# A change to a kernel

A Trainium2 kernel in Tile. Each change is traced through the code before it is run; then its result is given, and at the end why.

## The inputs

From the reference program:

~~~python
kernel_name = 'mk_adj_resnorm_d4_adj_256_d8f031'
~~~

The reference program's inputs, by name, type and shape:

~~~text
x: float32 [32, 512, 256]
adj: float32 [32, 512, 512]
L0_gnn_eps: float32 [1]
L0_gnn_W1: float32 [256, 512]
L0_gnn_b1: float32 [512]
L0_gnn_W2: float32 [512, 256]
L0_gnn_b2: float32 [256]
L1_gnn_W: float32 [256, 256]
L1_gnn_b: float32 [256]
L1_gnn_alpha: float32 []
L2_gnn_W_rel: float32 [256, 256]
L2_gnn_b_rel: float32 [256]
L2_gnn_W_root: float32 [256, 256]
L2_gnn_ln_gamma: float32 [256]
L2_gnn_ln_beta: float32 [256]
L3_gnn_epsilon: float32 []
L3_gnn_W1: float32 [256, 1024]
L3_gnn_b1: float32 [1024]
L3_gnn_rms_weight: float32 [1024]
L3_gnn_W2: float32 [1024, 256]
L3_gnn_b2: float32 [256]
~~~

## The kernel

This version passes the check below.

~~~python
from contextlib import ExitStack
from dataclasses import dataclass, field
from itertools import cycle
import concourse.bass as bass
import concourse.tile as tile
from concourse import mybir
from concourse.masks import make_identity
from concourse._compat import with_exitstack
F32 = mybir.dt.float32
AF = mybir.ActivationFunctionType
ALU = mybir.AluOpType
P = 128
Q = 32
LN_EPS = 1e-5
RMS_EPS = 1e-6
def span(ap):
    n = 1
    for d in ap.shape[1:]:
        n *= d
    return n
def in_psum(x):
    return isinstance(x, Part) and x.room.pool.psum
def matmul_time(n):
    return (0.223 if n <= 128 else 0.003 + n * 0.00167), 0.163
def flip_time(n):
    return 0.001 + n * 0.00085, 0.163
def vector_time(n):
    return 0.06 + n * 0.00106, 0.085
def columns_time(n):
    return 0.12 + n * 0.00106, 0.085
def stats_time(n):
    return 0.095 + n * 0.00092, 0.082
def scalar_time(n, columns):
    return 0.035 + n * 0.00089 + columns * 0.113, 0.105
def total_time(n, columns):
    return 0.187 + n * 0.00089 + columns * 0.1, 0.1
def gpsimd_time(n):
    return 0.15 + n * 0.0024, 0.05
def power_time(n):
    return 0.37 + n * 0.158, 0.04
ISSUE, ADVANCE, AFTER, LANES = 0.45, 1.5, 0.35, 8
def wire_time(kbytes):
    return kbytes / 385
HAND = dict(tensor=0.25, vector=0.13, scalar=0.13, gpsimd=0.18, sync=0.2)
SOON = 0.03
YIELD = 0.8
RULES = [(50, 2, last, near) for last in (12, 20) for near in (0, 0.5, 1)]
class Pool:
    def __init__(self, tiles, grain, spare, psum):
        self.tiles, self.grain, self.spare, self.psum = tiles, grain, spare, psum
        self.clear()
    def clear(self):
        self.rooms = [None] * len(self.tiles)
    def free(self):
        return sorted(
            (0.0 if r is None else r.until, i)
            for i, r in enumerate(self.rooms)
            if r is None or not r.left
        )
class Room:
    def __init__(self, pool):
        self.pool = pool
        self.uses = 0
        self.clear()
    def clear(self):
        self.index = None
        self.left = self.uses
        self.until = 0.0
class Part:
    def __init__(self, room, model=None, steps=()):
        self.room, self.steps = room, steps
        self.model = room.pool.tiles[0] if model is None else model
        self.shape = self.model.shape
    def then(self, step):
        return Part(self.room, step(self.model), (*self.steps, step))
    def __getitem__(self, i):
        return self.then(lambda v: v[i])
    def shaped(self, *shape):
        n = 1
        for d in shape:
            n *= d
        names = "abcd"[: len(shape)]
        kw = dict(zip(names, shape))
        return self.then(
            lambda v: v[:, 0:n].rearrange(f"p ({' '.join(names)}) -> p {' '.join(names)}", **kw)
        )
    def strided(self, offset, *dims):
        return self.then(
            lambda v: bass.AP(
                tensor=v.tensor, offset=v.offset + offset, ap=[list(v.ap[0]), *map(list, dims)]
            )
        )
    def spread(self, *shape):
        return self.then(lambda v: v.to_broadcast(list(shape)))
    def place(self):
        v = self.room.pool.tiles[self.room.index]
        for step in self.steps:
            v = step(v)
        return v
@dataclass
class Op:
    graph: int
    rank: tuple
    ways: dict
    port: set
    yields: bool
    kbytes: float
    rooms: list = field(default_factory=list)
    behind: int = 0
    then: list = field(default_factory=list)
    start: float = 0.0
    way: str = ""
class Plan:
    def __init__(self, nc, flight):
        self.nc = nc
        self.flight = flight
        self.ops = []
        self.graph = 0
        self.writer, self.readers = {}, {}
    def grains(self, x):
        part = isinstance(x, Part)
        key, ap = (x.room, x.model) if part else (x.tensor.name, x)
        grain = x.room.pool.grain if part else P
        starts = [ap.offset % ap.ap[0][0]]
        dims = list(ap.ap)[1:]
        for step, n in dims[:-1]:
            starts = [s + step * i for s in starts for i in range(n)] if step else starts
        step, n = dims[-1]
        return {
            (key, g)
            for s in starts
            for g in range(s // grain, (s + step * (n - 1)) // grain + 1)
        }
    def add(self, ways, out, ins, ordered=None, port=(), kbytes=0):
        me = len(self.ops)
        op = Op(self.graph, (self.graph, me), ways, port, "scalar" in ways, kbytes)
        self.ops.append(op)
        before, results = set(), set()
        writes = self.grains(out) if out is not None else set()
        if ordered is not None:
            writes = writes | {(ordered, "order")}
        reads = set().union(*(self.grains(x) for x in ins)) if ins else set()
        for g in reads:
            if g in self.writer:
                results.add(self.writer[g])
        for g in reads - writes:
            self.readers.setdefault(g, []).append(me)
        for g in writes:
            if g in self.writer:
                before.add(self.writer[g])
            before.update(self.readers.pop(g, ()))
            self.writer[g] = me
        before = (before | results) - {me}
        for i in before:
            self.ops[i].then.append((me, i in results))
        op.behind = len(before)
        for x in (out, *ins):
            if isinstance(x, Part) and x.room not in op.rooms:
                op.rooms.append(x.room)
                x.room.uses += 1
    def do(self, out, *ways, ordered=None, scrap=None):
        ins = []
        port = set()
        for e, method, _, args, kw in ways:
            tiles = [x for x in (*args, *kw.values()) if isinstance(x, (bass.AP, Part))]
            ins += tiles
            if e == "gpsimd" and kw.get("op") != ALU.pow or e == "vector" and not (
                method.startswith("bn_") or any(in_psum(x) for x in tiles)
            ):
                port.add(e)
        def issue(engine, method, args, kw):
            def put(x):
                return x.place() if isinstance(x, Part) else x
            kw = {k: put(x) for k, x in kw.items()}
            if scrap is not None:
                kw["accum_out"] = put(out)
            to = put(out) if scrap is None else scrap
            getattr(getattr(self.nc, engine), method)(to, *(put(x) for x in args), **kw)
        self.add(
            {
                e: (times, lambda e=e, m=method, args=args, kw=kw: issue(e, m, args, kw))
                for e, method, times, args, kw in ways
            },
            out, ins, ordered, port,
        )
    def move(self, out, src, kbytes, inward=True):
        def issue():
            self.nc.sync.dma_start(*(x.place() if isinstance(x, Part) else x for x in (out, src)))
        self.add(
            {"sync": ((ISSUE, ADVANCE + wire_time(kbytes) + AFTER), issue)},
            out if inward else None, [src] if isinstance(src, Part) else [], kbytes=kbytes,
        )
    def needs(self, pace, near):
        work, need = {}, []
        for op in self.ops:
            t = op.ways.get("tensor")
            need.append(work.get(op.graph, 0.0) * pace if t else 1e3)
            if t:
                work[op.graph] = work.get(op.graph, 0.0) + t[0][0]
        between = [20.0] * len(self.ops)
        for i in range(len(self.ops) - 1, -1, -1):
            op = self.ops[i]
            cost = min(sum(w[0]) for w in op.ways.values()) + 0.1
            for n, _ in op.then:
                if self.ops[n].graph == op.graph:
                    need[i] = min(need[i], need[n] - cost)
                    step = 0.0 if "tensor" in self.ops[n].ways else between[n] + cost
                    between[i] = min(between[i], step)
        return [
            t if "tensor" in op.ways else t + near * b
            for op, t, b in zip(self.ops, need, between)
        ]
    def best(self):
        rule = min(RULES, key=lambda rule: self.order(*rule)[0])
        return self.order(*rule)[1]
    def order(self, period, pace, last, near):
        final = max(op.graph for op in self.ops) - self.flight + 1
        rank = [
            (min(op.graph, final) * period + max(op.graph - final, 0) * last + need, i)
            for i, (op, need) in enumerate(zip(self.ops, self.needs(pace, near)))
        ]
        behind = [op.behind for op in self.ops]
        ready = [dict.fromkeys(op.ways, 0.0) for op in self.ops]
        left = {}
        for op in self.ops:
            left[op.graph] = left.get(op.graph, 0) + 1
            for r in op.rooms:
                r.clear()
                r.pool.clear()
        free = dict.fromkeys(("tensor", "vector", "scalar", "gpsimd", "sync"), 0.0)
        oldest, port, wire, lanes = 0, 0.0, 0.0, [0.0] * LANES
        can_start = {i for i, n in enumerate(behind) if not n}
        done = []
        while can_start:
            while oldest in left and not left[oldest]:
                oldest += 1
            room_at = {}
            def rooms_free(op):
                count = {}
                for r in op.rooms:
                    if r.index is None:
                        count[r.pool] = count.get(r.pool, 0) + 1
                at = 0.0
                for pool, n in count.items():
                    if pool not in room_at:
                        room_at[pool] = pool.free()
                    n += pool.spare[min(op.graph - oldest, len(pool.spare) - 1)]
                    if op.graph - oldest >= self.flight or n > len(room_at[pool]):
                        return None
                    at = max(at, room_at[pool][n - 1][0])
                return at
            best = {}
            for i in can_start:
                op = self.ops[i]
                wait = rooms_free(op)
                if wait is None:
                    continue
                if op.kbytes:
                    wait = max(wait, lanes[0])
                at = {
                    e: max(free[e], wait, ready[i][e], port if e in op.port else 0.0)
                    for e in op.ways
                }
                way = min(at, key=lambda e: at[e] + sum(op.ways[e][0]) + (YIELD if op.yields and e == "vector" else 0.0))
                best.setdefault(way, []).append((at[way], rank[i], i))
            if not best:
                return 1e12, None
            t, engine = min((min(c)[0], e) for e, c in best.items())
            soon = t + (1e-6 if engine == "tensor" else SOON)
            _, t, i = min((r, s, i) for s, r, i in best[engine] if s <= soon)
            op = self.ops[i]
            op.start, op.way = t, engine
            busy, tail = op.ways[engine][0]
            free[engine] = t + busy
            end = t + busy + tail
            if op.kbytes:
                wire = max(wire, t + ADVANCE) + wire_time(op.kbytes)
                end = wire + AFTER
                lanes = [*lanes[1:], end]
            if engine in op.port:
                port = end
            for r in op.rooms:
                if r.index is None:
                    r.index = r.pool.free()[0][1]
                    r.pool.rooms[r.index] = r
                r.left -= 1
                r.until = max(r.until, end + 0.1)
            left[op.graph] -= 1
            for n, result in op.then:
                behind[n] -= 1
                for e in ready[n]:
                    if e != engine or e != "tensor" and result:
                        ready[n][e] = max(ready[n][e], end + HAND[e])
                if not behind[n]:
                    can_start.add(n)
            can_start.remove(i)
            done.append(op)
        return max(op.start for op in done), done
@with_exitstack
def tile_gnn_stack(ctx: ExitStack, tc: tile.TileContext, a: dict, out: bass.AP):
    nc = tc.nc
    B, N, D = a["x"].shape
    NC = N // P
    DC = D // P
    HID0 = a["L0_gnn_W1"].shape[1]
    HID3 = a["L3_gnn_W1"].shape[1]
    FC0 = HID0 // P
    FC3 = HID3 // P
    HC = NC // 2
    TH = N // 2
    FH = FC3 // 2
    FLIGHT, ROOMS, SMALL = 4, 36, 12
    const = ctx.enter_context(tc.tile_pool(name="const", bufs=1))
    work = ctx.enter_context(tc.tile_pool(name="work", bufs=1))
    psum = ctx.enter_context(tc.tile_pool(name="psum", bufs=1, space=bass.MemoryType.PSUM))
    plan = Plan(nc, FLIGHT)
    def pool(kind, name, n, size, grain, spare):
        return Pool(
            [kind.tile([P, size], F32, tag=f"{name}{i}", name=f"{name}{i}") for i in range(n)],
            grain, spare, kind is psum,
        )
    banks = pool(psum, "ps", 8, N, N, (0, 1, 1))
    rooms = pool(work, "room", ROOMS, NC * D, P, (0, 4, 6, 8))
    smalls = pool(work, "few", SMALL, 64, 4, (0, 2, 4))
    def vector(method, n, *args, **kw):
        return "vector", method, vector_time(n), args, kw
    def gpsimd(method, n, *args, **kw):
        return "gpsimd", method, gpsimd_time(n), args, kw
    def scalar(func, n, x, times=scalar_time, **kw):
        columns = sum(k in ("scale", "bias") and not isinstance(v, float) for k, v in kw.items())
        return "scalar", "activation", times(n, columns), (x,), dict(func=func, **kw)
    def mm(o, lhsT, rhs, first, last):
        kw = dict(start=first, stop=last, skip_group_check=True)
        way = "tensor", "matmul", matmul_time(rhs.shape[-1]), (lhsT, rhs), kw
        plan.do(o, way, ordered=o.room)
    def flip(o, x):
        plan.do(o, ("tensor", "transpose", flip_time(P), (x, ident), {}), ordered=o.room)
    def act(o, x, func, **kw):
        plan.do(o, scalar(func, span(o), x, **kw))
    def total(o, x, func, **kw):
        plan.do(o, scalar(func, span(x), x, times=total_time, **kw), scrap=next(scraps))
    def copy(o, x):
        plan.do(o, scalar(AF.Copy, span(o), x), vector("tensor_copy", span(o), x))
    def both(method, o, x, y, engines):
        plan.do(o, *(e(method, span(o), x, y) for e in engines))
    def add(o, x, y, *engines):
        both("tensor_add", o, x, y, engines or (vector,))
    def sub(o, x, y, *engines):
        both("tensor_sub", o, x, y, engines or (vector,))
    def mul(o, x, y):
        both("tensor_mul", o, x, y, (vector,))
    def ts(o, x, s1, s2, op0, op1=None):
        kw = dict(op0=op0) if op1 is None else dict(op0=op0, op1=op1)
        plan.do(o, vector("tensor_scalar", span(o), x, s1, s2, **kw))
    def stt(o, x, s, y, op0, op1):
        times = (vector_time if isinstance(s, float) else columns_time)(span(o))
        way = "vector", "scalar_tensor_tensor", times, (x, s, y), dict(op0=op0, op1=op1)
        plan.do(o, way)
    def carry(o, x):
        plan.move(o, x, P * span(o) / 256)
    def inv_sqrt(o, x):
        n = span(o)
        plan.do(
            o, ("gpsimd", "tensor_tensor", power_time(n), (x, mhalf[:, 0:n]), dict(op=ALU.pow))
        )
    def room(*shape):
        return Part(Room(rooms)).shaped(*shape)
    def small(*shape):
        return Part(Room(smalls)).shaped(*shape)
    def bank(*shape):
        return Part(Room(banks)).shaped(*shape)
    def tok():
        return room(NC, D)
    def half(t, h):
        return t[:, h * HC : (h + 1) * HC]
    class Wide:
        def __init__(self, n):
            self.n = n
            self.rooms = [room(2, N) for _ in range(n // 2)]
        def chunk(self, f):
            return self.rooms[f // 2][:, f % 2, :]
        def pair(self, f):
            return self.rooms[f // 2]
    def constant(name, shape):
        return const.tile(shape, F32, tag=name, name=name)
    def row(name):
        v = a[name]
        t = constant(name, [P, v.shape[0]])
        plan.move(t, v.partition_broadcast(P), v.shape[0] / 2)
        return t
    def col(name):
        v = a[name]
        t = constant(name + "_c", [P, v.shape[0] // P])
        plan.move(t, v.rearrange("(c p) -> p c", p=P), v.shape[0] / 2)
        return t
    def weight(name):
        w = a[name]
        t = constant(name, [P, w.shape[0] // P, w.shape[1]])
        size = w.shape[0] * w.shape[1] / 256
        plan.move(t, w.rearrange("(c p) f -> p c f", p=P), size)
        return t
    ctx.enter_context(nc.allow_non_contiguous_dma(reason="small vectors, once"))
    ident = constant("ident", [P, P])
    make_identity(nc, ident)
    mhalf = constant("mhalf", [P, 2 * NC])
    scraps = [constant(f"scrap{i}", [P, D]) for i in range(2)]
    nc.vector.memset(scraps[0], 0.0)
    nc.vector.memset(mhalf, -0.5)
    def seven(x, y, z, product, take, put):
        product("m1", x, True)
        take(x, 0, 0)
        product("m5", z, True)
        take(z, 1, 1)
        product("m2", y, True)
        put(y, 0, 0, True)
        product("m6", x, False)
        take(x, 0, 1)
        product("m3", z, False)
        put(z, 0, 1, True)
        product("m7", x, False)
        put(x, 1, 1, True)
        product("m4", x, False)
        put(x, 1, 0, False)
    def left_sums(left, a21, s):
        sub(s[2], left["m1"], a21)
        add(s[0], a21, left["m4"])
        sub(s[1], s[0], left["m1"])
        sub(s[3], left["m2"], s[1])
        left.update(m5=s[0], m6=s[1], m7=s[2], m3=s[3])
    def right_sums(b11, b12, b21, b22, t, t3):
        sub(t[0], b12, b11)
        sub(t[1], b22, t[0])
        sub(t3, b22, b12)
        sub(t[2], b21, t[1])
        return dict(m1=b11, m2=b21, m3=b22, m4=t[2], m5=t[0], m6=t[1], m7=t3)
    def weight_sums(name, a11, a12, a21, a22):
        t = constant(name, [P, 3, *a11.shape[1:]])
        left = dict(m1=a11, m2=a12, m4=a22)
        left_sums(left, a21, (a21, *(t[:, i] for i in range(3))))
        return left
    def quarters(W):
        n = W.shape[-1] // 2
        return (W[:, k, i * n : (i + 1) * n] for i in range(2) for k in range(2))
    def blocks_of(*halves):
        return (W[:, :, i * P : (i + 1) * P] for i in range(2) for W in halves)
    class Adjacency:
        def __init__(self, b):
            self.halves = [room(HC, N) for _ in range(2)]
            for m in range(NC):
                chunk = self.halves[m // HC][:, m % HC, :]
                plan.move(chunk, a["adj"][b][:, m, :], P * N / 256)
            a11, a12, a21, a22 = (
                self.halves[j][:, :, i * TH : (i + 1) * TH] for i in range(2) for j in range(2)
            )
            self.left = dict(m1=a11, m2=a12, m4=a22)
            self.a21 = a21
        def sums(self):
            with_diagonal, others = room(HC, 2, TH), room(2, HC, TH)
            s1, s3 = (with_diagonal[:, :, i, :] for i in range(2))
            s2, s4 = (others[:, i] for i in range(2))
            left_sums(self.left, self.a21, (s1, s2, s3, s4))
            self.loops = [
                *(self.halves[j].strided(j * TH, (N + P, HC), (1, P)) for j in range(2)),
                *(with_diagonal.strided(i * TH, (N + P, HC), (1, P)) for i in range(2)),
            ]
            kept = room(4, HC, P)
            self.plain = [kept[:, i] for i in range(4)]
            for d, o in zip(self.plain, self.loops):
                if plan.graph:
                    carry(d, o)
                else:
                    copy(d, o)
        def restore(self):
            for d, o in zip(self.plain, self.loops):
                carry(o, d)
        def with_loops(self, loop):
            for d, o in zip(self.plain, self.loops):
                add(o, d, loop.unsqueeze(1).to_broadcast(list(o.shape)), vector)
        def row_sums(self):
            rows = room(N)
            s1, a11, a12 = self.left["m5"], self.left["m1"], self.left["m2"]
            add(rows[:, TH:N], s1[:, 0, :], s1[:, 1, :])
            add(rows[:, 0:TH], a11[:, 0, :], a11[:, 1, :])
            for k in range(HC):
                add(rows[:, 0:TH], rows[:, 0:TH], a12[:, k, :])
            return rows
    def aggregate(x, adjacency):
        aT = room(DC, N)
        blocks = [
            x[:, j * HC : (j + 1) * HC, k * P : (k + 1) * P] for j in range(2) for k in range(2)
        ]
        t = room(4, HC, P)
        right = right_sums(*blocks, [t[:, i] for i in range(3)], t[:, 3])
        def product(m, ps, first):
            for k in range(HC):
                mm(ps, right[m][:, k, :], adjacency.left[m][:, k, :], first and k == 0, k == HC - 1)
        def block(i, k):
            return aT[:, k, i * TH : (i + 1) * TH]
        def take(ps, i, k):
            copy(block(i, k), ps)
        def put(ps, i, k, more):
            if more:
                add(block(i, k), ps, block(i, k))
            else:
                take(ps, i, k)
        seven(*(bank(TH) for _ in range(3)), product, take, put)
        return aT
    def dense_tok(steps, h):
        ps = bank(HC, D)
        for n, (xT, W) in enumerate(steps):
            for i in range(HC):
                c = h * HC + i
                mm(
                    ps[:, i, :], xT[:, c * P : (c + 1) * P], W,
                    n == 0 and i == 0, n == len(steps) - 1,
                )
        return ps
    def dense_feat(aT, left, bias, hT, done):
        n = hT.n // 2
        t = room(3, TH)
        blocks = [aT[:, k, j * TH : (j + 1) * TH] for k in range(2) for j in range(2)]
        right = right_sums(*blocks, [t[:, i, :] for i in range(3)], blocks[1])
        for f0 in range(0, n, 2):
            def product(m, ps, first):
                for i in range(2):
                    w = left[m][:, (f0 + i) * P : (f0 + i + 1) * P]
                    mm(ps[:, i, :], w, right[m], first and i == 0, True)
            def block(i, j):
                return hT.pair(i * n + f0)[:, :, j * TH : (j + 1) * TH]
            def take(ps, i, j):
                for e in range(2):
                    f = i * n + f0 + e
                    act(block(i, j)[:, e], ps[:, e, :], AF.Identity, bias=bias[:, f : f + 1])
            def put(ps, i, j, more):
                if more:
                    add(block(i, j), ps, block(i, j))
                else:
                    take(ps, i, j)
                if i != j:
                    done(i * n + f0)
            seven(*(bank(2, TH) for _ in range(3)), product, take, put)
    def dense_sums(upper, lower):
        right = {}
        for pairs in zip(upper, lower):
            blocks = [x[:, :, j * TH : (j + 1) * TH] for x in pairs for j in range(2)]
            sums = right_sums(*blocks, [room(2, TH) for _ in range(3)], blocks[1])
            for m, x in sums.items():
                right.setdefault(m, []).extend(x[:, e, :] for e in range(2))
        return right
    def dense_add(x, right, left, done):
        def block(i, j):
            return x[:, j * HC : (j + 1) * HC, i * P : (i + 1) * P]
        def product(m, ps, first):
            n = len(right[m])
            for k in range(n):
                for i in range(HC):
                    mm(
                        ps[:, i, :], right[m][k][:, i * P : (i + 1) * P], left[m][:, k, :],
                        first and i == 0 and k == 0, k == n - 1,
                    )
        def take(ps, i, j):
            add(block(i, j), ps, block(i, j))
        def put(ps, i, j, more):
            take(ps, i, j)
            if i == 1:
                done(j)
        seven(*(bank(HC, P) for _ in range(3)), product, take, put)
    def column_sums(t, put):
        few = small(16)
        plan.do(
            few,
            (
                "vector", "tensor_reduce", vector_time(N), (t.shaped(N // Q, Q),),
                dict(axis=mybir.AxisListType.X, op=ALU.add, apply_transpose=True),
            ),
        )
        for q in range(1, P // Q):
            add(few[0:Q], few[0:Q], few[q * Q : (q + 1) * Q])
        for q in range(P // Q):
            put(slice(q * Q, (q + 1) * Q), few[0:Q, q :: P // Q])
    class Norm:
        def __init__(self, r):
            self.r = r
            few = small(64)
            self.first, self.less, self.second = (few[:, i * NC : (i + 1) * NC] for i in range(3))
            self.ve, self.rstd, self.shift = (few[:, 16 + 8 * i : 24 + 8 * i] for i in range(3))
            self.few = few[:, 40:64]
            self.squares, self.n = self.second, D
        def half(self, h):
            chunks = range(h * HC, (h + 1) * HC)
            for c in chunks:
                total(self.first[:, c : c + 1], self.r[:, c, :], AF.Identity)
            mine = slice(h * HC, (h + 1) * HC)
            ts(self.less[:, mine], self.first[:, mine], -1.0 / D, None, ALU.mult)
            for c in chunks:
                total(
                    self.second[:, c : c + 1], self.r[:, c, :], AF.Square,
                    bias=self.less[:, c : c + 1],
                )
        def scales(self, *affine):
            self.last = len(affine) - 1
            for i, (m, plus) in enumerate(affine):
                o = self.ve[:, i * NC : (i + 1) * NC]
                ts(o, self.squares, m / self.n, plus, ALU.mult, ALU.add)
            n = len(affine) * NC
            inv_sqrt(self.rstd[:, 0:n], self.ve[:, 0:n])
        def scaled(self, i=0):
            y = self.r if i == self.last else tok()
            s, shift = (t[:, i * NC : (i + 1) * NC] for t in (self.rstd, self.shift))
            mul(shift, self.less, s)
            for c in range(NC):
                r, scale = self.r[:, c, :], s[:, c : c + 1]
                plan.do(
                    y[:, c, :],
                    vector(
                        "tensor_scalar", D, r, self.less[:, c : c + 1], scale,
                        op0=ALU.add, op1=ALU.mult,
                    ),
                    scalar(AF.Identity, D, r, scale=scale, bias=shift[:, c : c + 1]),
                )
            return y
    class NormOnVector(Norm):
        def half(self, h):
            means = self.few.then(lambda v: v[:, 0 : 2 * NC].rearrange("p (c i) -> p c i", i=2))
            for c in range(h * HC, (h + 1) * HC):
                st = self.few[:, 8 + 6 * (c % HC) : 14 + 6 * (c % HC)]
                plan.do(st, ("vector", "bn_stats", stats_time(D), (self.r[:, c, :],), {}))
                plan.do(means[:, c, :], ("vector", "bn_aggr", stats_time(6), (st,), {}))
            mine = slice(h * HC, (h + 1) * HC)
            ts(self.less[:, mine], means[:, mine, 0], -1.0, None, ALU.mult)
            self.squares, self.n = means[:, :, 1], 1
    def plus_row(x, r):
        for c in range(NC):
            add(x[:, c, :], x[:, c, :], r, gpsimd)
    def fold_norm(W, name):
        ps = bank(N)[:, 0:D]
        for k in range(DC):
            mm(ps, be_2[:, k : k + 1].to_broadcast([P, P]), W[:, k, :], k == 0, k == DC - 1)
        shift = constant(name, [P, D])
        copy(shift, ps)
        for k in range(DC):
            ts(W[:, k, :], W[:, k, :], g_2[:, k : k + 1], None, ALU.mult)
        return shift
    def load_x(b):
        x = tok()
        plan.move(x, a["x"][b].rearrange("(p c) d -> p c d", c=NC), N * D / 256)
        return x
    def layer0(x, adjacency):
        adjacency.sums()
        adjacency.with_loops(loop0)
        aT = aggregate(x, adjacency)
        adjacency.restore()
        plus_row(x, b2_0)
        h1 = Wide(FC0)
        dense_feat(aT, A1_0, b1_0, h1, lambda f: act(h1.pair(f), h1.pair(f), AF.Relu))
        norm = Norm(x)
        dense_add(x, dense_sums(h1.rooms[:1], h1.rooms[1:]), A2_0, norm.half)
        norm.scales((1.0, LN_EPS))
        return norm.scaled()
    def layer1(x, adjacency):
        rows = adjacency.row_sums()
        aT = aggregate(x, adjacency)
        rs = small(NC)
        column_sums(rows, lambda p, sums: ts(rs[p], sums, 1.0, None, ALU.mult))
        v, neg = tok(), tok()
        norm = Norm(v)
        for h in range(2):
            ps = dense_tok([(aT[:, k, :], W_1[:, k, :]) for k in range(DC)], h)
            for i in range(HC):
                c = h * HC + i
                stt(v[:, c, :], b_1, rs[:, c : c + 1], ps[:, i, :], ALU.mult, ALU.add)
            act(half(neg, h), half(v, h), AF.Relu, scale=-1.0)
            stt(half(x, h), half(neg, h), nalpha, half(x, h), ALU.mult, ALU.add)
            stt(half(v, h), half(v, h), 0.0, half(x, h), ALU.max, ALU.add)
            norm.half(h)
        norm.scales((1.0 + LN_EPS, LN_EPS * LN_EPS), (0.25, 0.25 * LN_EPS))
        h = norm.scaled(0)
        xx = norm.scaled(1)
        u = tok()
        for c in range(NC):
            stt(u[:, c, :], shift_rel, rs[:, c : c + 1], shift_2, ALU.mult, ALU.add)
        return h, xx, u
    def layer2(h, xx, u, adjacency):
        aT = aggregate(h, adjacency)
        hT = Wide(DC)
        for j in range(DC):
            ps = bank(N)
            for c in range(NC):
                flip(ps[:, c * P : (c + 1) * P], h[:, c, j * P : (j + 1) * P])
            copy(hT.chunk(j), ps)
        norm = Norm(xx)
        def done(h):
            stt(half(xx, h), half(u, h), 0.0, half(xx, h), ALU.max, ALU.add)
            norm.half(h)
        dense_add(u, dense_sums(hT.rooms, [aT]), A_2, done)
        adjacency.with_loops(loop3)
        norm.scales((1.0, LN_EPS))
        return norm.scaled()
    def layer3(x, adjacency, b):
        aT = aggregate(x, adjacency)
        plus_row(x, b2_3)
        hT, acc = Wide(FC3), room(N)
        def squares(f):
            sq = room(2, N)
            act(sq, hT.pair(f), AF.Square)
            if f == 0:
                add(acc, sq[:, 0, :], sq[:, 1, :])
            else:
                add(acc, acc, sq[:, 0, :])
                add(acc, acc, sq[:, 1, :])
        dense_feat(aT, A1_3, b1_3, hT, squares)
        few = small(2, NC)
        ve, rstd = few[:, 0, :], few[:, 1, :]
        column_sums(acc, lambda p, sums: ts(ve[p], sums, 1.0 / HID3, RMS_EPS, ALU.mult, ALU.add))
        inv_sqrt(rstd, ve)
        pr = bank(N)
        for c in range(NC):
            flip(pr[:, c * P : (c + 1) * P], rstd[:, c : c + 1].spread(P, P))
        right = {}
        for q in range(0, FH, 2):
            for f in (q, q + 1, FH + q, FH + q + 1):
                mul(hT.chunk(f), hT.chunk(f), pr)
                act(hT.chunk(f), hT.chunk(f), AF.Silu, scale=w_3[:, f : f + 1])
            for m, t in dense_sums([hT.pair(q)], [hT.pair(FH + q)]).items():
                right[m] = right.get(m, []) + t
        norm = NormOnVector(x)
        dense_add(x, right, A2_3, norm.half)
        norm.scales((1.0, LN_EPS))
        y = norm.scaled()
        place = out[b].rearrange("(p c) d -> p c d", c=NC)
        plan.move(place, y, N * D / 256, inward=False)
    plan.graph = -1
    idle, zeros = bank(D), scraps[0]
    for _ in range(9):
        mm(idle, zeros[:, 0:P], zeros, True, True)
    plan.graph = 0
    scraps = cycle(scraps)
    eps0 = row("L0_gnn_eps")
    x = load_x(0)
    adjacency = Adjacency(0)
    one_eps0 = constant("one_eps0", [P, 1])
    ts(one_eps0, eps0, 1.0, None, ALU.add)
    loop0 = constant("loop0", [P, P])
    ts(loop0, ident, one_eps0, None, ALU.mult)
    W1_0 = weight("L0_gnn_W1")
    A1_0 = weight_sums("A1_0", *quarters(W1_0))
    b1_0 = col("L0_gnn_b1")
    b2_0 = row("L0_gnn_b2")
    W2_0 = weight("L0_gnn_W2")
    A2_0 = weight_sums("A2_0", *blocks_of(W2_0[:, 0:2], W2_0[:, 2:]))
    alpha = row("L1_gnn_alpha")
    nalpha = constant("nalpha", [P, 1])
    ts(nalpha, alpha, -1.0, None, ALU.mult)
    W_1 = weight("L1_gnn_W")
    b_1 = row("L1_gnn_b")
    x = layer0(x, adjacency)
    Wrel = weight("L2_gnn_W_rel")
    Wroot = weight("L2_gnn_W_root")
    b_2 = row("L2_gnn_b_rel")
    g_2 = col("L2_gnn_ln_gamma")
    be_2 = col("L2_gnn_ln_beta")
    shift_rel = fold_norm(Wrel, "shift_rel")
    shift_2 = fold_norm(Wroot, "shift_2")
    add(shift_2, shift_2, b_2)
    A_2 = weight_sums("A_2", *blocks_of(Wroot, Wrel))
    h = layer1(x, adjacency)
    W1_3 = weight("L3_gnn_W1")
    W2_3 = weight("L3_gnn_W2")
    b1_3 = col("L3_gnn_b1")
    w_3 = col("L3_gnn_rms_weight")
    b2_3 = row("L3_gnn_b2")
    eps3 = row("L3_gnn_epsilon")
    loop3 = constant("loop3", [P, P])
    ts(loop3, ident, eps3, None, ALU.mult)
    A1_3 = weight_sums("A1_3", *quarters(W1_3))
    A2_3 = weight_sums("A2_3", *blocks_of(W2_3[:, 0:FH], W2_3[:, FH:]))
    layer3(layer2(*h, adjacency), adjacency, 0)
    for b in range(1, B):
        plan.graph = b
        x, adjacency = load_x(b), Adjacency(b)
        h = layer1(layer0(x, adjacency), adjacency)
        layer3(layer2(*h, adjacency), adjacency, b)
    with tc.manual_schedule():
        for op in plan.best():
            op.ways[op.way][1]()
_OUT = ((32, 512, 256), "float32")
def kernel(**inputs):
    import numpy as _np
    import concourse.bacc as _bacc
    import concourse.tile as _tile
    from concourse import mybir as _mybir
    from concourse.bass_utils import run_bass_kernel_spmd as _run
    nc = _bacc.Bacc("TRN2", target_bir_lowering=False, num_devices=1)
    arrays, args = {}, {}
    for name, v in inputs.items():
        v = _np.asarray(v)
        if name == "adj":
            b, n, m = v.shape
            v = v.reshape(b, 128, n // 128, 128, m // 128).transpose(0, 3, 4, 2, 1)
            v = v.reshape(b, 128, m // 128, n)
        elif name == "L1_gnn_W":
            v = v.T
        v = _np.ascontiguousarray(v)
        if v.ndim == 0:
            v = v.reshape(1)
        arrays[f"in_{name}_dram"] = v
        args[name] = nc.dram_tensor(
            f"in_{name}_dram", v.shape, _mybir.dt.from_np(v.dtype), kind="ExternalInput"
        ).ap()
    out = nc.dram_tensor(
        "out_0_dram", _OUT[0], _mybir.dt.from_np(_np.dtype(_OUT[1])), kind="ExternalOutput"
    ).ap()
    with _tile.TileContext(nc) as tc:
        tile_gnn_stack(tc, args, out)
    r = _run(nc, [arrays], core_ids=[0])
    return r.results[0]["out_0_dram"]
~~~

## The check

Each version is built for the chip and then run in the instruction-level simulator with its race detector on. The run must end, and the outputs must be finite and agree with the reference within bounds. A version can fail by a data race, a semaphore race, a deadlock, NaN or inf, wrong values, a read of memory that it has not written, or a refusal by the build. The simulator fills memory that was never written with NaN and refuses most reads of bytes that still belong to an earlier tile. Tile gives a tile its slot at its first write; tiles of one tag take their slots in the order in which the code first writes them, while other ready work may be reordered; a deadlock over slots is found when the kernel is built. The race detector takes semaphore waits and drains, with what follows from them, as order. Queue order serves between TensorE's matmuls and transposes, except in the row-tile case below; on another engine it does not order a compute instruction's write after an earlier compute instruction's read, whatever the distance. It also counts as data races, when nothing orders them, two engines on one PSUM bank and 32-partition quadrant, reads included; two matmuls from different row tiles of one tiling mode into one bank and quadrant; and two Pool instructions in which different Q7 cores both read or both write the same 16 partitions, the cores being counted from each operand's start partition. A wait on an engine's compute instruction covers its earlier compute instructions. Most reads of SBUF or PSUM bytes last written under another tensor's name are refused, padding included.

## Change 1, to the kernel above

~~~diff
--- before.py
+++ after.py
@@ -18,8 +18,6 @@
     for d in ap.shape[1:]:
         n *= d
     return n
-def in_psum(x):
-    return isinstance(x, Part) and x.room.pool.psum
 def matmul_time(n):
     return (0.223 if n <= 128 else 0.003 + n * 0.00167), 0.163
 def flip_time(n):
@@ -34,11 +32,9 @@
     return 0.035 + n * 0.00089 + columns * 0.113, 0.105
 def total_time(n, columns):
     return 0.187 + n * 0.00089 + columns * 0.1, 0.1
-def gpsimd_time(n):
-    return 0.15 + n * 0.0024, 0.05
 def power_time(n):
     return 0.37 + n * 0.158, 0.04
-ISSUE, ADVANCE, AFTER, LANES = 0.45, 1.5, 0.35, 8
+ISSUE, ADVANCE, AFTER, LANES = dict(sync=0.45, gpsimd=1.2), 1.5, 0.35, 8
 def wire_time(kbytes):
     return kbytes / 385
 HAND = dict(tensor=0.25, vector=0.13, scalar=0.13, gpsimd=0.18, sync=0.2)
@@ -46,8 +42,8 @@
 YIELD = 0.8
 RULES = [(50, 2, last, near) for last in (12, 20) for near in (0, 0.5, 1)]
 class Pool:
-    def __init__(self, tiles, grain, spare, psum):
-        self.tiles, self.grain, self.spare, self.psum = tiles, grain, spare, psum
+    def __init__(self, tiles, grain, spare):
+        self.tiles, self.grain, self.spare = tiles, grain, spare
         self.clear()
     def clear(self):
         self.rooms = [None] * len(self.tiles)
@@ -100,9 +96,7 @@
 @dataclass
 class Op:
     graph: int
-    rank: tuple
     ways: dict
-    port: set
     yields: bool
     kbytes: float
     rooms: list = field(default_factory=list)
@@ -118,6 +112,8 @@
         self.graph = 0
         self.writer, self.readers = {}, {}
     def grains(self, x):
+        if isinstance(x, str):
+            return {x}
         part = isinstance(x, Part)
         key, ap = (x.room, x.model) if part else (x.tensor.name, x)
         grain = x.room.pool.grain if part else P
@@ -126,17 +122,19 @@
         for step, n in dims[:-1]:
             starts = [s + step * i for s in starts for i in range(n)] if step else starts
         step, n = dims[-1]
+        first = ap.offset // ap.ap[0][0]
         return {
-            (key, g)
+            (key, g, q)
             for s in starts
             for g in range(s // grain, (s + step * (n - 1)) // grain + 1)
+            for q in range(first // Q, (first + ap.shape[0] - 1) // Q + 1)
         }
-    def add(self, ways, out, ins, ordered=None, port=(), kbytes=0):
+    def add(self, ways, out, ins, ordered=None, kbytes=0):
         me = len(self.ops)
-        op = Op(self.graph, (self.graph, me), ways, port, "scalar" in ways, kbytes)
+        op = Op(self.graph, ways, "scalar" in ways, kbytes)
         self.ops.append(op)
         before, results = set(), set()
-        writes = self.grains(out) if out is not None else set()
+        writes = self.grains(out)
         if ordered is not None:
             writes = writes | {(ordered, "order")}
         reads = set().union(*(self.grains(x) for x in ins)) if ins else set()
@@ -160,14 +158,9 @@
                 x.room.uses += 1
     def do(self, out, *ways, ordered=None, scrap=None):
         ins = []
-        port = set()
         for e, method, _, args, kw in ways:
             tiles = [x for x in (*args, *kw.values()) if isinstance(x, (bass.AP, Part))]
             ins += tiles
-            if e == "gpsimd" and kw.get("op") != ALU.pow or e == "vector" and not (
-                method.startswith("bn_") or any(in_psum(x) for x in tiles)
-            ):
-                port.add(e)
         def issue(engine, method, args, kw):
             def put(x):
                 return x.place() if isinstance(x, Part) else x
@@ -181,14 +174,15 @@
                 e: (times, lambda e=e, m=method, args=args, kw=kw: issue(e, m, args, kw))
                 for e, method, times, args, kw in ways
             },
-            out, ins, ordered, port,
+            out, ins, ordered,
         )
-    def move(self, out, src, kbytes, inward=True):
+    def move(self, out, src, kbytes, engine="sync", into=None, outof=None, **kw):
         def issue():
-            self.nc.sync.dma_start(*(x.place() if isinstance(x, Part) else x for x in (out, src)))
+            to, of = (x.place() if isinstance(x, Part) else x for x in (out, src))
+            getattr(self.nc, engine).dma_start(to, of, **kw)
         self.add(
-            {"sync": ((ISSUE, ADVANCE + wire_time(kbytes) + AFTER), issue)},
-            out if inward else None, [src] if isinstance(src, Part) else [], kbytes=kbytes,
+            {engine: ((ISSUE[engine], ADVANCE + wire_time(kbytes) + AFTER), issue)},
+            into or out, [x for x in (outof, src) if isinstance(x, (str, Part))], kbytes=kbytes,
         )
     def needs(self, pace, near):
         work, need = {}, []
@@ -228,7 +222,7 @@
                 r.clear()
                 r.pool.clear()
         free = dict.fromkeys(("tensor", "vector", "scalar", "gpsimd", "sync"), 0.0)
-        oldest, port, wire, lanes = 0, 0.0, 0.0, [0.0] * LANES
+        oldest, wire, lanes = 0, 0.0, [0.0] * LANES
         can_start = {i for i, n in enumerate(behind) if not n}
         done = []
         while can_start:
@@ -255,13 +249,12 @@
                 wait = rooms_free(op)
                 if wait is None:
                     continue
-                if op.kbytes:
+                if op.kbytes and "sync" in op.ways:
                     wait = max(wait, lanes[0])
-                at = {
-                    e: max(free[e], wait, ready[i][e], port if e in op.port else 0.0)
-                    for e in op.ways
-                }
-                way = min(at, key=lambda e: at[e] + sum(op.ways[e][0]) + (YIELD if op.yields and e == "vector" else 0.0))
+                at = {e: max(free[e], wait, ready[i][e]) for e in op.ways}
+                way = min(
+                    at, key=lambda e: at[e] + sum(op.ways[e][0]) + YIELD * (op.yields and e == "vector")
+                )
                 best.setdefault(way, []).append((at[way], rank[i], i))
             if not best:
                 return 1e12, None
@@ -276,9 +269,8 @@
             if op.kbytes:
                 wire = max(wire, t + ADVANCE) + wire_time(op.kbytes)
                 end = wire + AFTER
-                lanes = [*lanes[1:], end]
-            if engine in op.port:
-                port = end
+                if engine == "sync":
+                    lanes = [*lanes[1:], end]
             for r in op.rooms:
                 if r.index is None:
                     r.index = r.pool.free()[0][1]
@@ -309,23 +301,25 @@
     HC = NC // 2
     TH = N // 2
     FH = FC3 // 2
-    FLIGHT, ROOMS, SMALL = 4, 36, 12
+    FLIGHT, ROOMS, SMALL = 4, 36, 11
     const = ctx.enter_context(tc.tile_pool(name="const", bufs=1))
     work = ctx.enter_context(tc.tile_pool(name="work", bufs=1))
     psum = ctx.enter_context(tc.tile_pool(name="psum", bufs=1, space=bass.MemoryType.PSUM))
+    memory = ctx.enter_context(tc.tile_pool(name="memory", bufs=1, space=bass.MemoryType.DRAM))
     plan = Plan(nc, FLIGHT)
+    lines = cycle([memory.tile([N], F32, tag=f"line{i}", name=f"line{i}") for i in range(FLIGHT)])
+    def alone():
+        return plan.graph in (0, B - 1)
     def pool(kind, name, n, size, grain, spare):
         return Pool(
             [kind.tile([P, size], F32, tag=f"{name}{i}", name=f"{name}{i}") for i in range(n)],
-            grain, spare, kind is psum,
+            grain, spare,
         )
     banks = pool(psum, "ps", 8, N, N, (0, 1, 1))
     rooms = pool(work, "room", ROOMS, NC * D, P, (0, 4, 6, 8))
     smalls = pool(work, "few", SMALL, 64, 4, (0, 2, 4))
     def vector(method, n, *args, **kw):
         return "vector", method, vector_time(n), args, kw
-    def gpsimd(method, n, *args, **kw):
-        return "gpsimd", method, gpsimd_time(n), args, kw
     def scalar(func, n, x, times=scalar_time, **kw):
         columns = sum(k in ("scale", "bias") and not isinstance(v, float) for k, v in kw.items())
         return "scalar", "activation", times(n, columns), (x,), dict(func=func, **kw)
@@ -341,14 +335,12 @@
         plan.do(o, scalar(func, span(x), x, times=total_time, **kw), scrap=next(scraps))
     def copy(o, x):
         plan.do(o, scalar(AF.Copy, span(o), x), vector("tensor_copy", span(o), x))
-    def both(method, o, x, y, engines):
-        plan.do(o, *(e(method, span(o), x, y) for e in engines))
-    def add(o, x, y, *engines):
-        both("tensor_add", o, x, y, engines or (vector,))
-    def sub(o, x, y, *engines):
-        both("tensor_sub", o, x, y, engines or (vector,))
+    def add(o, x, y):
+        plan.do(o, vector("tensor_add", span(o), x, y))
+    def sub(o, x, y):
+        plan.do(o, vector("tensor_sub", span(o), x, y))
     def mul(o, x, y):
-        both("tensor_mul", o, x, y, (vector,))
+        plan.do(o, vector("tensor_mul", span(o), x, y))
     def ts(o, x, s1, s2, op0, op1=None):
         kw = dict(op0=op0) if op1 is None else dict(op0=op0, op1=op1)
         plan.do(o, vector("tensor_scalar", span(o), x, s1, s2, **kw))
@@ -357,11 +349,13 @@
         way = "vector", "scalar_tensor_tensor", times, (x, s, y), dict(op0=op0, op1=op1)
         plan.do(o, way)
     def carry(o, x):
-        plan.move(o, x, P * span(o) / 256)
+        plan.move(o, x, o.shape[0] * span(o) / 256)
+    def pour(o, x):
+        plan.move(o, x, P * span(o) / 256, engine="gpsimd", outof=o, accum_op=ALU.add)
     def inv_sqrt(o, x):
-        n = span(o)
+        n, p = span(o), o.shape[0]
         plan.do(
-            o, ("gpsimd", "tensor_tensor", power_time(n), (x, mhalf[:, 0:n]), dict(op=ALU.pow))
+            o, ("gpsimd", "tensor_tensor", power_time(n), (x, mhalf[0:p, 0:n]), dict(op=ALU.pow))
         )
     def room(*shape):
         return Part(Room(rooms)).shaped(*shape)
@@ -402,7 +396,7 @@
     ctx.enter_context(nc.allow_non_contiguous_dma(reason="small vectors, once"))
     ident = constant("ident", [P, P])
     make_identity(nc, ident)
-    mhalf = constant("mhalf", [P, 2 * NC])
+    mhalf = constant("mhalf", [P, N // Q])
     scraps = [constant(f"scrap{i}", [P, D]) for i in range(2)]
     nc.vector.memset(scraps[0], 0.0)
     nc.vector.memset(mhalf, -0.5)
@@ -475,7 +469,11 @@
                 carry(o, d)
         def with_loops(self, loop):
             for d, o in zip(self.plain, self.loops):
-                add(o, d, loop.unsqueeze(1).to_broadcast(list(o.shape)), vector)
+                loops = loop.unsqueeze(1).to_broadcast(list(o.shape))
+                if alone():
+                    add(o, d, loops)
+                else:
+                    pour(o, loops)
         def row_sums(self):
             rows = room(N)
             s1, a11, a12 = self.left["m5"], self.left["m1"], self.left["m2"]
@@ -565,8 +563,8 @@
             if i == 1:
                 done(j)
         seven(*(bank(HC, P) for _ in range(3)), product, take, put)
-    def column_sums(t, put):
-        few = small(16)
+    def column_sums(t):
+        few = small(N // Q)
         plan.do(
             few,
             (
@@ -576,8 +574,10 @@
         )
         for q in range(1, P // Q):
             add(few[0:Q], few[0:Q], few[q * Q : (q + 1) * Q])
+        return few[0:Q]
+    def by_token(o, sums, *ops):
         for q in range(P // Q):
-            put(slice(q * Q, (q + 1) * Q), few[0:Q, q :: P // Q])
+            ts(o[q * Q : (q + 1) * Q], sums[:, q :: P // Q], *ops)
     class Norm:
         def __init__(self, r):
             self.r = r
@@ -629,9 +629,45 @@
             mine = slice(h * HC, (h + 1) * HC)
             ts(self.less[:, mine], means[:, mine, 0], -1.0, None, ALU.mult)
             self.squares, self.n = means[:, :, 1], 1
+    def turned(h):
+        hT = Wide(DC)
+        if alone():
+            for k in range(DC):
+                ps = bank(N)
+                for c in range(NC):
+                    flip(ps[:, c * P : (c + 1) * P], h[:, c, k * P : (k + 1) * P])
+                copy(hT.chunk(k), ps)
+        else:
+            squares = Wide(DC)
+            for k in range(DC):
+                o = squares.chunk(k)
+                plan.do(o, vector("transpose", N, h[:, :, k * P : (k + 1) * P]))
+            places = [slice(q * Q, (q + 1) * Q) for q in range(P // Q)]
+            to, of = (x.pair(0).then(lambda v: v.rearrange("p k (c i) -> p (k c) i", i=P)) for x in (hT, squares))
+            for p in places:
+                for q in places:
+                    carry(to[p, :, q], of[q, :, p])
+        return hT
+    def everywhere(sums, ops):
+        if alone():
+            few = small(2, NC)
+            ve, power = few[:, 0, :], few[:, 1, :]
+            by_token(ve, sums, *ops)
+            inv_sqrt(power, ve)
+            o = bank(N)
+            for c in range(NC):
+                flip(o[:, c * P : (c + 1) * P], power[:, c : c + 1].spread(P, P))
+        else:
+            few = small(2, N // Q)
+            ve, power = few[0:Q, 0, :], few[0:Q, 1, :]
+            ts(ve, sums, *ops)
+            inv_sqrt(power, ve)
+            o, line = room(N), next(lines)
+            plan.move(line.rearrange("(m i) -> i m", i=Q), power, N / 256, into=line.tensor.name)
+            plan.move(o, line.partition_broadcast(P), P * N / 256, outof=line.tensor.name)
+        return o
     def plus_row(x, r):
-        for c in range(NC):
-            add(x[:, c, :], x[:, c, :], r, gpsimd)
+        pour(x, r.unsqueeze(1).to_broadcast([P, NC, D]))
     def fold_norm(W, name):
         ps = bank(N)[:, 0:D]
         for k in range(DC):
@@ -661,7 +697,7 @@
         rows = adjacency.row_sums()
         aT = aggregate(x, adjacency)
         rs = small(NC)
-        column_sums(rows, lambda p, sums: ts(rs[p], sums, 1.0, None, ALU.mult))
+        by_token(rs, column_sums(rows), 1.0, None, ALU.mult)
         v, neg = tok(), tok()
         norm = Norm(v)
         for h in range(2):
@@ -682,12 +718,7 @@
         return h, xx, u
     def layer2(h, xx, u, adjacency):
         aT = aggregate(h, adjacency)
-        hT = Wide(DC)
-        for j in range(DC):
-            ps = bank(N)
-            for c in range(NC):
-                flip(ps[:, c * P : (c + 1) * P], h[:, c, j * P : (j + 1) * P])
-            copy(hT.chunk(j), ps)
+        hT = turned(h)
         norm = Norm(xx)
         def done(h):
             stt(half(xx, h), half(u, h), 0.0, half(xx, h), ALU.max, ALU.add)
@@ -709,13 +740,7 @@
                 add(acc, acc, sq[:, 0, :])
                 add(acc, acc, sq[:, 1, :])
         dense_feat(aT, A1_3, b1_3, hT, squares)
-        few = small(2, NC)
-        ve, rstd = few[:, 0, :], few[:, 1, :]
-        column_sums(acc, lambda p, sums: ts(ve[p], sums, 1.0 / HID3, RMS_EPS, ALU.mult, ALU.add))
-        inv_sqrt(rstd, ve)
-        pr = bank(N)
-        for c in range(NC):
-            flip(pr[:, c * P : (c + 1) * P], rstd[:, c : c + 1].spread(P, P))
+        pr = everywhere(column_sums(acc), (1.0 / HID3, RMS_EPS, ALU.mult, ALU.add))
         right = {}
         for q in range(0, FH, 2):
             for f in (q, q + 1, FH + q, FH + q + 1):
@@ -728,7 +753,7 @@
         norm.scales((1.0, LN_EPS))
         y = norm.scaled()
         place = out[b].rearrange("(p c) d -> p c d", c=NC)
-        plan.move(place, y, N * D / 256, inward=False)
+        plan.move(place, y, N * D / 256, into=f"out{b}")
     plan.graph = -1
     idle, zeros = bank(D), scraps[0]
     for _ in range(9):
~~~

### Trace

1. Hunks in order.
 - `in_psum`, `gpsimd_time`, `Pool.psum`, `Op.rank` and `Op.port` go. `ISSUE` becomes a dict.
 - `grains` accepts strings and adds a 32-partition index to its keys.
 - `add` loses `port`. `move` gains `engine`, `into`, `outof` and extra keywords.
 - `order` drops the shared port and keeps `lanes` for sync only.
 - `SMALL` goes from 12 to 11. A DRAM pool with four `line` tiles and `alone()` appear.
 - `pour` is a GpSimd accumulating DMA, used by `with_loops` in middle graphs and by `plus_row` in every graph.
 - `mhalf` widens to 16 columns. `column_sums` is split, with `by_token` added. `turned` and `everywhere` replace inline code.
 - The store gets `into=f"out{b}"`.

2. Sizes. `out` is (32, 512, 256), so N=512, D=256, NC=4, DC=2, HC=2, TH=256, B=32. A room is 1024 fp32. `h1.rooms[:1]` and `W2_0[:, 2:]` give FC0=4. `mhalf` grows by 32 bytes per partition and the small pool shrinks by 256, so space does not tighten.

3. `grains` with quadrants. `first = ap.offset // ap.ap[0][0]` gives the start partition and `ap.shape[0]` the count. For `few[32:64]`, q is 1; for a full tile, q is 0 to 3. Overlapping accesses still share a key, and the `"order"` key of PSUM rooms is untouched. A string gives one key, so the write and read of one `line` meet. This closes.

4. `column_sums` and `everywhere`. After the reduction and adds, `few[j, m]` holds the sum for column 32m+j. `by_token` puts `sums[j, 4c+q]` at partition 32q+j, column c: the sum for column 128c+32q+j, as before. In the middle branch `line.rearrange("(m i) -> i m", i=Q)` stores `power[i, m]` at 32m+i, and the broadcast read returns the same order to all partitions. `mhalf[0:32, 0:16]` fits. The values agree.

5. `turned`, middle graphs. The vector transpose works on 32×32 blocks, as the Trainium skill's Vector engine page states. So `squares[32a+i, c, 32b+j] = h[32a+j, c, 128k+32b+i]`. The wanted `hT[32p+f, c, 32q+i]` is `h[32q+i, c, 128k+32p+f] = squares[32q+f, c, 32p+i]`, which is `of[q, :, p]`. All 16 pairs of p and q are covered. Each DMA takes its partitions from dim 0. The input is [128, 4, 128] and the output [128, 512], with equal element counts; whether the builder compares ranks is not printed.

6. `pour` as an operation. Accumulate belongs on the GpSimd queue by the Trainium skill's DMA page, and a source may repeat through a step of 0. The destination `strided(j * TH, (N + P, HC), (1, P))` ends at 256+640+128=1024 for j=1, inside the room. No element is named twice. The operands are legal.

7. `pour` as a node of the plan. The call is `plan.move(o, x, ..., outof=o, accum_op=ALU.add)`, and reads are registered by `[x for x in (outof, src) if isinstance(x, (str, Part))]`. The destination room is a `Part`, so it is ordered. The source is `loop.unsqueeze(1).to_broadcast(...)` or `r.unsqueeze(1).to_broadcast([P, NC, D])`. These come from `constant(...)` tiles, not from `Part`, so they are filtered out. The old `plus_row` went through `do`, whose `isinstance(x, (bass.AP, Part))` did register `r`. Is the write of `r` still ahead of its read?

8. For `loop0` and `loop3`, graph 0 is `alone()` and reads them through `add`, so they keep a rank from graph 0. Middle graphs pour them later. That half is low risk.

9. For `b2_0`, the only reader is `plus_row`. Its load now has an empty `then`, so `needs` leaves it at `1e3`, and its rank in `order` is about 1000. Loads of graphs 1 to 3 rank near 50, 100 and 150, and graph 0 constants that feed matmuls rank lower than 1000 too. All of them can start at time 0: flight is 4, 36 rooms exist, and the spares 4, 6, 8 are met with three rooms per graph.

10. Order on sync. Ahead of `b2_0` stand 17 other constants, five graph 0 pieces and 15 pieces of graphs 1 to 3, about 37 issues or 16.6 µs at 0.45. In bytes: adjacency 16×256, x 4×512, weights 512+512+256×3, and `W1_3` and `W2_3` at 1024 each, about 10 MB. At 385 that is near 26 µs of wire. With eight lanes, `b2_0` issues at roughly 20 µs of model time.

11. When does the first `pour(x, b2_0)` become ready? It waits only for readers of `x` in graph 0: `right_sums` and products m1, m2, m3. Loads of `x` and adjacency end near 6 µs. The sums of 512 elements at 0.6 each and the diagonal adds bring the first matmul to about 10 µs. Ten matmuls of 0.43 reach the end of m3 near 15 µs. GpSimd is otherwise idle, and nothing in the plan holds the pour. It is therefore placed near 15 to 17 µs, ahead of the load.

12. Does Tile close it? `with tc.manual_schedule()` emits in `plan.best()` order. Tile's tracking orders a read after writes already emitted; a load emitted later becomes a write after the read. The pour then reads `b2_0` before anything wrote it. All six `RULES` share period 50 and pace 2 and differ only in `last` and `near`, so none restores the order.

13. `b2_3` has the same lost edge, but its pour is in layer 3 of graph 0, far later, when sync has had idle time. The reuse of four `line` tiles is tracked by string keys in the plan. The removed `port` was only a timing model.

14. Weighing. The arithmetic of `turned` and `everywhere` holds. The lost dependency on the constant source is in graph 0, and the rank of 1000 pushes the load behind the prefetches. The timing margin is a few microseconds of an estimate, and the builder's treatment of a read before the first write is not printed. The forecast is a read of never-written memory at the first `plus_row`.

Verdict before the run: it reads memory that it has not written, or goes out of bounds (chance of passing: 30 in 100).

### Result

The version read memory that it had not written, or went out of bounds.

~~~text
RuntimeError: Attempt to read data for sbuf tensor L0_gnn_b2_141 (id: 63) accessed memory that's uninitialized
~~~

## Trying a fix

Step 7 found this fault: `pour` drops its constant source from the plan's reads. `L0_gnn_b2_141` in the message is that source, the tile of `row("L0_gnn_b2")`, poured by `plus_row`; the missing edge let the pour be issued before its load.

~~~diff
--- before.py
+++ after.py
@@ -177,5 +177,5 @@
             out, ins, ordered,
         )
-    def move(self, out, src, kbytes, engine="sync", into=None, outof=None, **kw):
+    def move(self, out, src, kbytes, engine="sync", into=None, outof=(), **kw):
         def issue():
             to, of = (x.place() if isinstance(x, Part) else x for x in (out, src))
@@ -183,5 +183,5 @@
         self.add(
             {engine: ((ISSUE[engine], ADVANCE + wire_time(kbytes) + AFTER), issue)},
-            into or out, [x for x in (outof, src) if isinstance(x, (str, Part))], kbytes=kbytes,
+            into or out, [*outof, *([src] if isinstance(src, Part) else [])], kbytes=kbytes,
         )
     def needs(self, pace, near):
@@ -352,5 +352,5 @@
         plan.move(o, x, o.shape[0] * span(o) / 256)
     def pour(o, x):
-        plan.move(o, x, P * span(o) / 256, engine="gpsimd", outof=o, accum_op=ALU.add)
+        plan.move(o, x, P * span(o) / 256, engine="gpsimd", outof=(o, x), accum_op=ALU.add)
     def inv_sqrt(o, x):
         n, p = span(o), o.shape[0]
@@ -665,5 +665,5 @@
             o, line = room(N), next(lines)
             plan.move(line.rearrange("(m i) -> i m", i=Q), power, N / 256, into=line.tensor.name)
-            plan.move(o, line.partition_broadcast(P), P * N / 256, outof=line.tensor.name)
+            plan.move(o, line.partition_broadcast(P), P * N / 256, outof=(line.tensor.name,))
         return o
     def plus_row(x, r):
~~~

Every pour now reads both its destination and its constant, so `b2_0`, `b2_3`, `loop0` and `loop3` are each written before any pour that reads them in the emitted order. DRAM inputs with a partition step of 0 still stay out of `grains`. No space is added. The remaining risk is a second fault in the DMA turns, the `line` round trip or the accumulating DMAs, which the early stop could have hidden; the trace's arithmetic supports them. Chance of passing: 80 in 100.

The patched version passed the check.

The run confirms that registering the constant source gives the pour its missing order: a cure, with no part of the change given up. The same line covers `b2_3`, `loop0` and `loop3`, which no run tested alone. The pass also leaves no fault of the check in the `line` round trip or the DMA turns; the patched version was not run on a chip. The code shows no other place to mend.

## Why change 1 failed

An operand that an operation reads and does not write orders it in this plan only if it reaches `add` among `ins`. Of its sources, `move` let through strings and `Part` objects alone, while a view of a `constant` tile is neither. Before the change `plus_row` went through `do`, which collected `(bass.AP, Part)`, so the load had an edge to its reader and took its rank from it.

A chip would be harmed too (not run): by the code the DMA would add whatever the SBUF held into `x`.

The trace in hindsight. The forecast was right, by the right cause. Step 7 decided it, with "so they are filtered out"; steps 9 to 12 follow the lost edge to the late load. The recount holds: 17 constants, 5 and 15 pieces make 37 issues, 16.65 µs at 0.45; ten matmuls of 0.43.

The times in steps 10 and 11 are model estimates; step 10's byte sum leaves out the vectors, which `row` and `col` cost at over 1 MB more, and that only makes the load later. Step 12's emission order under `manual_schedule()` rested on builder code that is not printed; the results support it. Step 13's claim that sync "has had idle time" before the `b2_3` pour is a guess that no run settled: the first stopped before it, and the patched version orders that load as well. Its pass bears out the arithmetic of steps 4 and 5 and the operands of step 6.

To carry over. When an operation moves to another helper of a hand-written scheduler, check that the new helper registers every operand kind the old one did, constant tiles included. A load whose only reader is unregistered loses both its order and its urgency.
